# A change to a kernel

A Trainium2 kernel in raw Bass. Each change is traced through the code before it is run; then its result is given, and at the end why.

## The inputs

The reference program's inputs, by name, type and shape:

~~~text
x: float32 [16, 256, 256]
ctx_1024: float32 [16, 120, 256]
mask_BxSxS2_ik1: int32 [16, 256, 120]
L0_xattn_Wq: float32 [256, 256]
L0_xattn_Wkv: float32 [256, 512]
L0_ffn_W1: float32 [8, 256, 1024]
L0_ffn_b1: float32 [8, 1024]
L0_ffn_W2: float32 [8, 1024, 256]
L0_ffn_b2: float32 [8, 256]
L0_ffn_gate_W: float32 [256, 8]
L0_ffn_shared_W: float32 [256, 256]
L0_ffn_shared_b: float32 [256]
L0_ffn_gamma: float32 [256]
L0_ffn_beta: float32 [256]
L1_xattn_Wq: float32 [256, 256]
L1_xattn_Wk: float32 [256, 256]
L1_xattn_Wv: float32 [256, 256]
L1_ffn_weight: float32 [256, 256]
L1_ffn_bias: float32 [256]
~~~

## The kernel

This version passes the check below. Parts that the changes do not touch are left out, as marked.

~~~python
from collections import namedtuple
from contextlib import ExitStack
import numpy as np
import concourse.bass as bass
from concourse import mybir
from concourse.bass import IndirectOffsetOnAxis
F32 = mybir.dt.float32
BF16 = mybir.dt.bfloat16
I32 = mybir.dt.int32
U32 = mybir.dt.uint32
ALU = mybir.AluOpType
ACT = mybir.ActivationFunctionType
AX = mybir.AxisListType
P = 128
B, S, D = 16, 256, 256
TOK = B * S
TILES = TOK // P
# ... lines 18 to 26 left out
GROUPS = 4
# ... lines 28 to 45 left out
Routing = namedtuple("Routing", "constants fill_buckets choose exps count keep_count places put "
                                "table tile_row tile_expert RANKS s_put s_tab s_rk s_fill GT")
# ... lines 48 to 50 left out
def ge(eng, sem, value):
    if isinstance(value, int) and value <= 0:
        return
    eng.wait_ge(sem, value)
# ... lines 55 to 61 left out
def build(nc, x, ctx, mask, wq0, wkv0, w1, b1, w2, b2, gate_w, shared_w, shared_b, gamma, beta,
          wq1, wk1, wv1, ffn_w, ffn_b, out):
# ... lines 64 to 71 left out
    with outer:
# ... lines 73 to 95 left out
        routing = routing_phase(nc, sem, rows, logits,
# ... lines 97 to 99 left out
        attention = attention_phase(nc, sem, past, routing, starts, ident, logits,
# ... lines 101 to 103 left out
        second = dict(
            wv=late("c_wv", [P, KC, D]), wkq=late("c_wkq", [P, KC, D]),
            wdT=late("c_wdT", [P, KC, D]), gam=late("c_gamma", [P, D]), fb=late("c_fb", [P, D]),
            half=late("c_minus_half", [P, 2]),
            s_w=sem("c_attention_weights"), s_fw=sem("c_ffn_weight"), s_vec=sem("c_vectors"))
        experts = expert_phase(nc, sem, past, routing, starts, ident, w1_sb, w2_sb,
                               b1_rows, s_b12, b2, s_w1, s_w2, early,
                               bucket_d, xn2_d, shared_d, acc_d,
                               second, gamma, wq1, wk1, wv1, ffn_w, ffn_b)
        rows.close()
        weights.close()
        last = second_phase(nc, sem, past, ident, second, mask, x2_d, acc_d, ctx, out)
# ... lines 116 to 141 left out
def routing_phase(nc, sem, rows, logits, lent, bucket_d, xn2_d, acc_d):
    def sb(name, shape, dt=F32):
        return rows.enter_context(nc.sbuf_tensor(name, shape, dt))
    GT = TILES // GROUPS
    NL = SLOT_TILES - EARLY_TILES
    WIDE = [P, GT, E]
    RANGES = ((0, FIRST_TILES), (FIRST_TILES, EARLY_TILES), (EARLY_TILES, SLOT_TILES))
    for g, (n0, n1) in enumerate(RANGES[0:2]):
        assert 2 * (g + 1) * GT * P - E * (P - 1) > (n1 - 1) * P
# ... lines 151 to 154 left out
    base_b = [sb(f"r_base{g}", [P, GT + 1, E], BF16) for g in range(GROUPS)]
# ... lines 156 to 164 left out
    mx = sb("r_mx", [P, GT])
    pb = sb("r_probs", WIDE)
    sm = sb("r_sum", [P, GT])
    rest = sb("r_rest", WIDE)
    oh = [sb(f"r_choice{k}", WIDE) for k in range(2)]
    sel = sb("r_sel", [P, GT + 1, E], BF16)
    best = sb("r_best", [P, GT])
    tmp = sb("r_tmp", WIDE)
    pk = sb("r_pk", [P, 2, GT])
    rank = sb("r_rank", [P, GT + 1, E])
    posk = sb("r_posk", [P, GT, 2])
# ... lines 176 to 190 left out
    s_d = sem("r_vector_step")
    s_shift = sem("r_logits_less_max")
    s_exp = sem("r_exp")
    s_sel = sem("r_selection")
    s_w = sem("r_weights_ready")
    s_base = sem("r_base_ready")
    s_rank = sem("r_ranks_psum")
    s_rk = sem("r_ranks_kept")
    s_place = sem("r_places_ready")
    s_put = [sem(f"r_groups{2 * i}{2 * i + 1}_placed") for i in range(GROUPS // 2)]
    s_tab = sem("r_tables_ready")
    CONSTANTS = 19
    UNMADE = 4
    RANKS = (GT + 1) * E
    steps = [0]
    def over_e(a, n=GT):
        return a.unsqueeze(2).broadcast_to([P, n, E])
    def over_t(a, n):
        return a.unsqueeze(1).broadcast_to([P, n, E])
    made_of = [0]
    def constants(pool, part):
        def const(i):
            i.then_inc(s_c, 1)
            made_of[0] += 1
        def made():
            pool.wait_ge(s_c, made_of[0])
        if part == 0:
            const(pool.memset(ones_b[:], 1.0))
            const(pool.memset(before_b[:], 1.0))
            const(pool.memset(sel[:], 0.0))
            const(pool.memset(zero, 0.0))
            const(pool.memset(fill, 0.0))
            const(pool.memset(fill_end[:], 0.0))
            const(pool.iota(ints[:, 0:E], [[-1, E]], base=E, channel_multiplier=0))
        elif part == 1:
            made()
            const(pool.affine_select(out=before_b[:], in_=before_b[:], compare_op=ALU.is_gt,
                                     fill=0.0, base=0, pattern=[[1, P]], channel_multiplier=-1))
            const(pool.tensor_copy(down[:], ints[:, 0:E]))
            made()
            const(pool.tensor_scalar(first_row[:], down[:], -float(TOK), float(E * TOK), ALU.mult,
                                     ALU.add))
            const(pool.iota(ints[:], [[1, NL]], base=0, channel_multiplier=0))
            made()
            const(pool.tensor_scalar(base_b[0][:], over_t(first_row[:], GT + 1), 1.0 / P, None,
                                     ALU.mult))
            const(pool.tensor_copy(tile_no[:], ints[:]))
        elif part == 2:
            made()
            const(pool.iota(ints[:], [[P, NL]], base=0, channel_multiplier=1))
            made()
            const(pool.tensor_copy(row_no[:], ints[:]))
            const(pool.tensor_scalar(to_spare[:], tile_no[:], -float(P), float(E * TOK), ALU.mult,
                                     ALU.add))
            made()
        else:
            fill_i = fill.bitcast(I32).rearrange("p (a q) c -> p a q c", q=P)
            const(pool.iota(fill_i[:, :, :, 0], [[0, 2], [1, P]], base=TOK, channel_multiplier=0))
            const(pool.iota(fill_end[:].bitcast(I32)[:, 0:1], [[0, 1]], base=TOK,
                            channel_multiplier=1))
            const(pool.iota(pay[:].bitcast(I32)[:, :, :, 0], [[P, TILES], [0, 2]], base=0,
                            channel_multiplier=1))
            assert made_of[0] == CONSTANTS, made_of[0]
    def fill_buckets(sp, part):
        sp.wait_ge(s_c, CONSTANTS)
        if part == 0:
            sp.dma_start(bucket_d[0:E * TOK, :].rearrange("(p n) c -> p n c", p=P), fill
                         ).then_inc(s_fill, 16)
        elif part == 1:
            sp.dma_start(bucket_d[E * TOK:E * TOK + P, :], fill_end[:]).then_inc(s_fill, 16)
            sp.dma_start(acc_d[TOK:, :], zero).then_inc(s_fill, 16)
        else:
            late_rows = TOK - UNMADE * P
            sp.dma_start(xn2_d[late_rows:, :].rearrange("(n p) d -> p n d", p=P),
                         zero.unsqueeze(1).broadcast_to([P, UNMADE + SPARE // P, D])
                         ).then_inc(s_fill, 16)
    def done(dve, ins):
        ins.then_inc(s_d, 1)
        steps[0] += 1
        dve.wait_ge(s_d, steps[0])
    def choose(dve, g, part):
        lg = logits[:, g * GT * E:(g + 1) * GT * E].rearrange("p (t e) -> p t e", e=E)
        weight = pay[:, g * GT:(g + 1) * GT]
        if part == 0:
            if g == 0:
                dve.wait_ge(s_c, CONSTANTS)
            done(dve, dve.tensor_reduce(mx[:], lg, AX.X, ALU.max))
# ... lines 278 to 283 stand in the diff
        elif part in (2, 4):
            k = part // 2 - 1
            left = (pb, rest)[k]
            done(dve, dve.tensor_reduce(pk[:, k, :], left[:], AX.X, ALU.max))
            done(dve, dve.tensor_tensor(tmp[:], left[:], over_e(pk[:, k, :]), ALU.is_equal))
            done(dve, dve.tensor_tensor(tmp[:], tmp[:], over_t(down[:], GT), ALU.mult))
        elif part in (3, 5):
            k = part // 2 - 1
            done(dve, dve.tensor_reduce(best[:], tmp[:], AX.X, ALU.max))
            done(dve, dve.tensor_tensor(oh[k][:], tmp[:], over_e(best[:]), ALU.is_equal))
            if k == 0:
                done(dve, dve.scalar_tensor_tensor(out=rest[:], in0=oh[0][:], scalar=-4.0,
                                                   in1=pb[:], op0=ALU.mult, op1=ALU.add))
            else:
                ge(dve, s_rank, g)
                dve.tensor_tensor(sel[:, 0:GT], oh[0][:], oh[1][:], ALU.add).then_inc(s_sel, 1)
        elif part == 6:
            done(dve, dve.tensor_tensor(sm[:], pk[:, 0, :], pk[:, 1, :], ALU.add))
            done(dve, dve.reciprocal(sm[:], sm[:]))
            for k in range(2):
                dve.scalar_tensor_tensor(out=weight[:, :, k, 1], in0=pk[:, k, :], scalar=2.0,
                                         in1=sm[:], op0=ALU.mult, op1=ALU.mult).then_inc(s_w, 1)
        else:
            dve.wait_ge(s_sel, g + 1)
            done(dve, dve.tensor_reduce(total[:], sel[:, 0:GT].rearrange("p t e -> p e t"), AX.X,
                                        ALU.add))
            dve.tensor_tensor(base_b[g + 1][:], base_b[g][:], over_t(total[:], GT + 1), ALU.add
                              ).then_inc(s_base, 1)
    def exps(act, g):
        act.wait_ge(s_shift, g + 1)
        act.activation(pb[:], pb[:], ACT.Exp).then_inc(s_exp, 1)
    def count(pe, g, at):
        if g == 0:
            pe.wait_ge(s_c, CONSTANTS)
        else:
            pe.wait_ge(s_base, g)
        pe.wait_ge(s_sel, g + 1)
        flat = sel[:].rearrange("p t e -> p (t e)")
        pe.matmul(at, before_b[:], flat, start=True, stop=False, skip_group_check=True)
        pe.matmul(at, ones_b[:], base_b[g][:].rearrange("p t e -> p (t e)"), start=False, stop=False,
                  skip_group_check=True)
        for n in range(1, GT + 1):
            i = pe.matmul(at[:, n * E:RANKS], ones_b[:], flat[:, 0:RANKS - n * E], start=False,
                          stop=(n == GT), skip_group_check=True)
        i.then_inc(s_rank, 1)
    def keep_count(dve, g, at):
        dve.wait_ge(s_rank, g + 1)
        dve.tensor_copy(rank[:].rearrange("p t e -> p (t e)"), at).then_inc(s_rk, 1)
    def places(dve, g):
        dve.wait_ge(s_rk, g + 1)
        for k in range(2):
            done(dve, dve.tensor_tensor(tmp[:], rank[:, 0:GT], oh[k][:], ALU.mult))
            done(dve, dve.tensor_reduce(posk[:, :, k], tmp[:], AX.X, ALU.add))
        dve.tensor_copy(place[:, g * GT:(g + 1) * GT, :], posk[:]).then_inc(s_place, 1)
    def put(pool, t, k):
        g = t // GT
        pool.wait_ge(s_place, g + 1)
        pool.wait_ge(s_w, 2 * g + 2)
        pool.wait_ge(s_fill, 64)
        if g % 2 == 1 and (t % GT, k) == (0, 0):
            pool.wait_ge(s_put[g // 2], 16 * 2 * GT)
        pool.indirect_dma_start(bucket_d, IndirectOffsetOnAxis(place[:, t, k:k + 1], 0),
                                pay[:, t, k, :], None).then_inc(s_put[g // 2], 16)
    def table(dve, g, part):
        n0, n1 = RANGES[g]
        last_table = g == len(RANGES) - 1
        n = n1 - n0
        wide = [P, n, E]
        last, begin = nt[3], nt[2]
        if part == 0:
            if g == 0:
                dve.wait_ge(s_rk, 1)
                done(dve, dve.tensor_tensor(nt_i[:], rank[:, GT], first_row[:], ALU.subtract))
            else:
                dve.wait_ge(s_rk, GROUPS if last_table else g + 1)
                done(dve, dve.tensor_tensor(start[:], rank[:, GT], first_row[:], ALU.subtract))
                done(dve, dve.scalar_tensor_tensor(out=start[:], in0=taken[:], scalar=-float(P),
                                                   in1=start[:], op0=ALU.mult, op1=ALU.add))
                done(dve, dve.tensor_scalar(nt_i[:], start[:], float(P - 1) if last_table else 0.0, None,
                                            ALU.add))
# ... lines 364 to 401 left out
    return Routing(constants, fill_buckets, choose, exps, count, keep_count, places, put, table,
                   tile_row, tile_expert, RANKS, s_put, s_tab, s_rk, s_fill, GT)
def attention_phase(nc, sem, past, routing, starts, ident, logits, w1_sb, s_w1, w1, w2_sb, s_w2,
# ... lines 405 to 407 left out
    with st:
# ... lines 409 to 415 left out
        wq = sb("a_wq", [P, KC, D])
# ... lines 417 to 463 left out
        s_wq, s_wkv, s_wsg = (sem(f"a_{n}_loaded") for n in ("wq", "wkv", "wsg_shared_b_beta"))
# ... lines 465 to 512 left out
        GT = routing.GT
        B1_AT = 3
        FIRST_PUT = 9
        counts = M_ps[:, 512 - routing.RANKS:512]
# ... lines 517 to 522 left out
        def sync(sp):
# ... lines 524 to 540 left out
            def store_xn2(t):
# ... lines 542 to 544 left out
                if t == 2 * GT:
                    sp.wait_ge(routing.s_fill, 64)
# ... lines 547 to 565 left out
            def load_weights():
                sp.dma_start(wkv[:], wkv0.rearrange("(k p) n -> p k n", p=P)).then_inc(s_wkv, 16)
                sp.dma_start(wq[:], wq0.rearrange("(k p) n -> p k n", p=P)).then_inc(s_wq, 16)
# ... lines 569 to 574 left out
            for b in CYCLES:
# ... lines 576 to 594 left out
                if 4 <= b < 7:
                    routing.fill_buckets(sp, b - 4)
                for c in {B - 5: (0, 1), B - 4: (2, 3), B - 3: (4, 5)}.get(b, ()):
# ... lines 598 to 605 left out
        def gpsimd(pool):
# ... lines 607 to 677 left out
            def put_some(b, n):
                for _ in range(n if FIRST_PUT <= b else 0):
                    if placed[0] < 4 * GT:
                        routing.put(pool, placed[0] // 2, placed[0] % 2)
                        placed[0] += 1
            for b in CYCLES:
# ... lines 684 to 688 left out
                if 1 <= b < 5:
                    routing.constants(pool, b - 1)
# ... lines 691 to 699 left out
            assert placed[0] == 4 * GT
# ... lines 701 to 710 left out
        def tensor(pe):
# ... lines 712 to 745 left out
            def queries(b):
# ... lines 747 to 753 left out
                for m in range(KC):
                    for k in range(KC):
                        i = pe.matmul(q_ps[:, m, :], wq[:, k, m * P:(m + 1) * P],
# ... lines 757 to 844 left out
            for b in CYCLES:
# ... lines 846 to 855 left out
                if counted_in(b) is not None:
                    routing.count(pe, counted_in(b), counts)
# ... lines 858 to 886 left out
            starts["first"](pe, 0, 0)
            weigh(t, 3)
            shared_gate(t - 2)
            starts["first"](pe, 0, 1)
# ... lines 891 to 895 left out
            starts["first"](pe, 1, 0)
            starts["first"](pe, 1, 1)
            starts["rows"](pe, 2)
            turn_xn2(t)
            starts["second"](pe, 0)
            shared_gate(t)
        def vector(dve):
# ... lines 903 to 959 left out
            def keep_shared(t):
# ... lines 961 to 966 left out
                if t % 2 == 1 and counted_in((t + 3) // 2) is not None:
                    routing.keep_count(dve, counted_in((t + 3) // 2), counts)
# ... lines 969 to 972 left out
            def choose_some(b, late):
                g, step = group_step(b)
                if 0 <= g < 2 and (step, late) == (0, True):
                    dve.wait_ge(s_sg, (g + 1) * GT)
                    routing.choose(dve, g, 0)
                if 0 <= g < 2 and step > 0:
                    for part in {(1, False): (1,), (1, True): (2, 3), (2, False): (4,),
                                 (2, True): (5, 7), (3, False): (), (3, True): (6,)}[step, late]:
                        routing.choose(dve, g, part)
                    if (step, late) == (3, False):
                        routing.places(dve, g)
                for g, part in {(13, False): ((0, 1),), (13, True): ((0, 2),), (14, False): ((0, 3),),
                                (14, True): ((1, 0),), (15, False): ((1, 1),),
                                (15, True): ((1, 2),)}.get((b, late), ()):
                    routing.table(dve, g, part)
                if (b, late) == (9, False):
                    routing.table(dve, 0, 0)
# ... lines 990 to 1020 left out
            routing.table(dve, 1, 3)
# ... lines 1022 to 1024 left out
        def scalar(act):
# ... lines 1026 to 1096 left out
            for b in CYCLES:
# ... lines 1098 to 1100 left out
                if 0 <= g < 2 and step == 1:
                    routing.exps(act, g)
# ... lines 1103 to 1118 left out
                    starts["keep"](act, 0)
                keep_probs(t + 1, 2)
                normalise1(b + 2)
                keep_probs(t + 1, 3)
                keep_xn2T(t - 1)
                keep_context(b + 2)
                keep_oT(t + 1)
            t = TILES - 1
            starts["gelu"](act, 0, 0)
            starts["gelu"](act, 0, 1)
            keep_xn2T(t - 1)
            starts["keep"](act, 1)
            starts["gelu_chunk"](act, 0)
            starts["gelu"](act, 1, 0)
            starts["gelu"](act, 1, 1)
            starts["keep"](act, 2)
            keep_xn2T(t)
            starts["gelu_chunk"](act, 1)
        past["attention"] = ((s_sg, TILES), (s_x2b, TILES))
        past["projected"] = ((s_q, B), (s_xnT_p, B))
        past["scores_read"] = ((s_S, TILES), (s_sub, 2 * TILES))
        past["probs_turned"] = ((s_T_p, 4 * TILES),)
        past["rows_stored"] = tuple((s, 16 * B) for s in s_x2st + s_xn2st + s_shst)
        past["first_rows"] = tuple((s, 16 * GT) for s in s_xn2st)
        past["shared_rows"] = s_shst
        return Programs(sync, gpsimd, tensor, vector, scalar)
def expert_phase(nc, sem, past, routing, starts, ident, w1_sb, w2_sb, b1_rows, s_b12, b2, s_w1, s_w2,
                 early, bucket_d, xn2_d, shared_d, acc_d, second, gamma, wq1, wk1, wv1, ffn_w, ffn_b):
    st = ExitStack()
    with st:
        def sb(name, shape, dt=F32):
            return st.enter_context(nc.sbuf_tensor(name, shape, dt))
        def ps(name, shape, dt=F32):
            return st.enter_context(nc.psum_tensor(name, shape, dt))
        NS = SLOT_TILES
        AHEAD = 4
        FIRST_ADD = CHUNKS // 2 + 1
        KEPT_Y = FIRST_ADD + 2
        iw, xg, xT, b1T, b1c = (early[k] for k in ("iw", "xg", "xT", "b1T", "b1c"))
        PARTS = ((0, 4), (4, FIRST_TILES), (FIRST_TILES, 14), (14, 19), (19, EARLY_TILES),
                 (EARLY_TILES, 40), (40, NS))
        FULL = 5
        tile_expert, tile_row = routing.tile_expert, routing.tile_row
        b2_bc = sb("b_b2", [P, E * D])
        w1c = [sb(f"b_w1_{i}", [P, KC * HID]) for i in range(2)]
        hT = [sb(f"b_hiddenT{i}", [P, HID]) for i in range(2)]
        y = [sb(f"b_y{i}", [P, D]) for i in range(KEPT_Y)]
        spare = early["spare"]
        chunk = [spare[:, i * CHUNK:(i + 1) * CHUNK] for i in range(CHUNK_RING)]
        wk, wq, wkT, wqT, fw = (spare[:, i * KC * D:(i + 1) * KC * D]
                                .rearrange("p (k d) -> p k d", k=KC) for i in range(5))
        vq, mg = wq, wk
        am, sc, rsc = (spare[:, (CHUNK_RING - 1) * CHUNK + i * 2 * NB:
                             (CHUNK_RING - 1) * CHUNK + (i + 1) * 2 * NB] for i in range(3))
        H_ps = [ps(f"b_H{i}", [P, HID]) for i in range(2)]
        y_ps = [ps(f"b_Y{i}", [P, 2 * D]) for i in range(2)]
        x_ps = ps("b_xT", [P, 2 * D])
        pre_bank = ps("b_pre", [P, 2 * D])
        pre_ps = pre_bank[:].rearrange("p (k d) -> p k d", k=KC)
        counts = pre_bank[:, 0:routing.RANKS]
        s_iw = [sem(f"b_slots{i}_fetched") for i in range(3)]
        s_x = [sem(f"b_rows{i}_gathered") for i in range(AHEAD)]
        s_ch = [sem(f"b_chunk{i}_loaded") for i in range(CHUNK_RING)]
        s_cg = sem("b_chunk_gelu")
        s_cst = [sem(f"b_chunk_pairs{i}_stored") for i in range(2)]
        s_added = sem("b_y_added")
        s_b1_p = sem("b_b1T_psum")
        s_b1 = sem("b_b1T_ready")
        s_wc = sem("b_tile_weights")
        s_xT_p = sem("b_xT_psum")
        s_xT = sem("b_xT_ready")
        s_h_p = sem("b_hidden_psum")
        s_gelu = sem("b_hidden_ready")
        s_y_p = sem("b_y_psum")
        s_yb = sem("b_y_bias_ready")
        s_y = sem("b_y_ready")
        s_pre_p = sem("b_constants_psum")
        s_pre = sem("b_constants_kept")
        s_q = sem("b_quantise_step")
        s_fwd = sem("b_fwd_ready")
# ... lines 1199 to 1207 stand in the diff
            for n in range(1, NS):
                body(n, n % 2, n == NS - 1)
        def gathered(n):
            return 16 * (n // AHEAD) + 16
        def fetched(part):
            return 16 * sum(b - a for a, b in PARTS[part % 3:part + 1:3])
        def slots(sp, part):
            sp.wait_ge(routing.s_put[part >= FULL], 16 * 2 * routing.GT * (1 if part < 2 else 2))
            sp.wait_ge(routing.s_tab, 1 if part < 2 else 2 if part < FULL else 3)
            if part >= 3:
                sp.wait_ge(s_iw[part % 3], fetched(part - 3))
            for n in range(*PARTS[part]):
                row = sp.value_load(tile_row[0:1, n:n + 1], min_val=0, max_val=E * TOK)
                sp.dma_start(iw[:, n, :], bucket_d[bass.ds(row, P), :]).then_inc(s_iw[part % 3], 16)
        def slots_there(eng, n):
            for part, (a, b) in enumerate(PARTS):
                if a <= n < b:
                    eng.wait_ge(s_iw[part % 3], fetched(part))
        def chunks_stored(eng, c):
            eng.wait_ge(s_cst[c // 2 % 2], 32 * (c // 4) + 32)
        def all_chunks_stored(eng):
            chunks_stored(eng, CHUNKS - 3)
            chunks_stored(eng, CHUNKS - 1)
        def load_b2(sp):
            for s, value in past["projected"]:
                sp.wait_ge(s, value)
            sp.dma_start(b2_bc[:], b2.rearrange("e d -> (e d)").partition_broadcast(P)
                         ).then_inc(s_b12, 16)
        def load_chunk(sp, c):
            for s in past["shared_rows"]:
                sp.wait_ge(s, 16 * (c + 1))
            if c >= CHUNK_RING:
                chunks_stored(sp, c - CHUNK_RING)
            sp.dma_start(chunk[c % CHUNK_RING].rearrange("p (t d) -> p t d", d=D),
                         shared_d[c * CHUNK // D * P:(c + 1) * CHUNK // D * P, :]
                         .rearrange("(t p) d -> p t d", p=P)).then_inc(s_ch[c % CHUNK_RING], 16)
        def gelu_chunk(act, c):
            i = c % CHUNK_RING
            act.wait_ge(s_ch[i], 16 * (c // CHUNK_RING) + 16)
            act.activation(chunk[i], chunk[i], ACT.Gelu).then_inc(s_cg, 1)
        def sync(sp):
            def store_chunk(c):
                sp.wait_ge(s_cg, c + 1)
                sp.dma_start(acc_d[c * CHUNK // D * P:(c + 1) * CHUNK // D * P, :]
                             .rearrange("(t p) d -> p t d", p=P),
                             chunk[c % CHUNK_RING].rearrange("p (t d) -> p t d", d=D)
                             ).then_inc(s_cst[c // 2 % 2], 16)
            store_chunk(0)
            store_chunk(1)
            slots(sp, 2)
            load_chunk(sp, CHUNK_RING)
            load_chunk(sp, CHUNK_RING + 1)
            slots(sp, 3)
            for c in range(2, CHUNKS, 2):
                store_chunk(c)
                store_chunk(c + 1)
                for later in range(c + CHUNK_RING, min(c + 2 + CHUNK_RING, CHUNKS)):
# ... lines 1265 to 1276 stand in the diff
                slots(sp, part)
            for dst, src in ((second["gam"], gamma), (second["fb"], ffn_b)):
                sp.dma_start(dst[:], src.partition_broadcast(P)).then_inc(second["s_vec"], 16)
        def gather(pool, n):
            if n == 0:
                for s, value in past["first_rows"]:
                    pool.wait_ge(s, value)
            if n == EARLY_TILES:
                for s, value in past["rows_stored"]:
                    pool.wait_ge(s, value)
            slots_there(pool, n)
            ge(pool, s_xT_p, n - AHEAD + 1)
            pool.indirect_dma_start(xg[n % AHEAD][:], None, xn2_d,
                                    IndirectOffsetOnAxis(iw[:].bitcast(I32)[:, n, 0:1], 0)
                                    ).then_inc(s_x[n % AHEAD], 16)
        def gpsimd(pool):
            def scatter(n):
                ge(pool, s_added, 16 * n)
                if n == 0:
                    all_chunks_stored(pool)
                pool.wait_ge(s_y, n + 1)
                pool.indirect_dma_start(acc_d, IndirectOffsetOnAxis(iw[:].bitcast(I32)[:, n, 0:1], 0),
                                        y[n % KEPT_Y][:], None, bounds_check=TOK + SPARE - 1,
                                        oob_is_err=True, compute_op=ALU.add
                                        ).then_inc(s_added, 16)
            def scatters_at(n):
                return 0 if n < FIRST_ADD else 2 if n >= EXTRA_ADD and n % 4 == 0 else 1
            added = 0
            for n in range(1, NS):
# ... lines 1306 to 1315 stand in the diff
                    if added < n:
                        scatter(added)
                        added += 1
                for t, k in puts[2:4]:
                    routing.put(pool, t, k)
                if n == EARLY_TILES:
                    pool.memset(second["half"][:], -0.5)
            assert added == NS - 1
            scatter(NS - 1)
        def rows_ps(n):
            return H_ps[1][:, 0:D] if n < 2 else x_ps[:, 0:D]
        def turn_b1(pe, at):
            pe.wait_ge(s_b12, 16)
            pe.transpose(at, b1_rows[:], ident[0:E * HB, 0:E * HB]).then_inc(s_b1_p, 1)
        def keep_b1(dve, at):
            dve.wait_ge(s_b1_p, 1)
            dve.tensor_copy(b1T[:], at).then_inc(s_b1, 1)
        def turn_rows(pe, n):
            pe.wait_ge(s_x[n % AHEAD], gathered(n))
            ge(pe, s_xT, n)
            if n == 0:
                for s, value in past["scores_read"]:
                    pe.wait_ge(s, value)
            for k in range(KC):
                j = pe.transpose(rows_ps(n)[:, k * P:(k + 1) * P], xg[n % AHEAD][:, k * P:(k + 1) * P],
                                 ident[:])
            j.then_inc(s_xT_p, 1)
        def first_product(pe, n, part):
            i = n % 2
            pe.wait_ge(s_xT, n + 1)
            pe.wait_ge(s_wc, n + 1)
            ge(pe, s_gelu, 2 * n - 3 + part)
            for c in range(part * HB // 2, (part + 1) * HB // 2):
                for k in range(KC):
                    j = pe.matmul(H_ps[i][:, c * P:(c + 1) * P],
                                  w1c[i][:, k * HID + c * P:k * HID + (c + 1) * P],
                                  xT[:, k * P:(k + 1) * P],
                                  start=(k == 0), stop=(k == KC - 1))
            j.then_inc(s_h_p, 1)
        def expert_of(eng, n):
            for table, at in ((1, 0), (2, FIRST_TILES), (3, EARLY_TILES)):
                if n == at:
                    eng.wait_ge(routing.s_tab, table)
            return eng.value_load(tile_expert[0:1, n:n + 1], min_val=0, max_val=E - 1)
        def second_product(pe, n):
            i = n % 2
            e = expert_of(pe, n)
            if n == 0:
                pe.wait_ge(s_w2, 16 * B)
            ge(pe, s_yb, n - 1)
            for c in range(HB):
                if c % (HB // 2) == 0:
                    pe.wait_ge(s_gelu, 2 * n + 1 + c // (HB // 2))
                j = pe.matmul(y_ps[i][:, 0:D], hT[i][:, c * P:(c + 1) * P],
                              w2_sb[:, bass.ds(e * (HB * D) + c * D, D)],
                              start=(c == 0), stop=(c == HB - 1))
            j.then_inc(s_y_p, 1)
        def tensor(pe):
            def turn_weights(src):
                for m in range(KC):
                    for k in range(KC):
                        j = pe.transpose(pre_ps[:, m, k * P:(k + 1) * P],
                                         src[:, k, m * P:(m + 1) * P], ident[:])
                j.then_inc(s_pre_p, 1)
            def weights_product():
                pe.wait_ge(s_pre, WQT)
                for k in range(KC):
                    for m in range(KC):
                        j = pe.matmul(pre_ps[:, k, :], wkT[:, m, k * P:(k + 1) * P],
                                      wqT[:, m, :], start=(m == 0), stop=(m == KC - 1))
                j.then_inc(s_pre_p, 1)
            def turn_ffn_weight():
                pe.wait_ge(s_fwd, 1)
                pe.wait_ge(s_pre, WKQ)
                for k in range(KC):
                    for u in range(2):
                        j = pe.transpose(pre_ps[:, k, u * P:(u + 1) * P],
                                         fw[:, u, k * P:(k + 1) * P], ident[:])
                j.then_inc(s_pre_p, 1)
            def body(n, i, last):
# ... lines 1396 to 1400 left out
                if n in COUNT_AT:
                    for s, value in past["attention"]:
                        pe.wait_ge(s, value)
                    ge(pe, routing.s_rk, COUNT_AT[n])
                    routing.count(pe, COUNT_AT[n], counts)
                if n == CONST_AT:
                    pe.wait_ge(second["s_w"], 48)
                    pe.wait_ge(routing.s_rk, GROUPS)
                    turn_weights(wk)
                if n == CONST_AT + 1:
                    pe.wait_ge(s_pre, WKT)
                    turn_weights(wq)
                if n == CONST_AT + 2:
                    weights_product()
                if n == CONST_AT + 6:
                    turn_ffn_weight()
                second_product(pe, n)
            tiles(body)
        def tile_weights(dve, n):
            i = n % 2
            if n == 0:
                dve.wait_ge(s_w1, 16 * B)
                dve.wait_ge(s_b1, 1)
                for s, value in past["scores_read"]:
                    dve.wait_ge(s, value)
            if n == 1:
                for s, value in past["probs_turned"]:
                    dve.wait_ge(s, value)
            e = expert_of(dve, n)
            ge(dve, s_gelu, 2 * n - 2)
            dve.tensor_copy(w1c[i][:], w1_sb[:, bass.ds(e * (KC * HID), KC * HID)])
            dve.tensor_copy(b1c[i][:], b1T[:, bass.ds(e * HB, HB)]).then_inc(s_wc, 1)
        def finish(dve, n):
            e = expert_of(dve, n)
            if n == 0:
                dve.wait_ge(s_b12, 32)
            if n == 2:
                for s, value in past["attention"] + past["rows_stored"]:
                    dve.wait_ge(s, value)
            dve.wait_ge(s_y_p, n + 1)
            ge(dve, s_added, 16 * (n - KEPT_Y + 1))
            j = n % KEPT_Y
            dve.tensor_tensor(y[j][:], y_ps[n % 2][:, 0:D], b2_bc[:, bass.ds(e * D, D)],
                              ALU.add).then_inc(s_yb, 1)
            slots_there(dve, n)
            dve.wait_ge(s_yb, n + 1)
            dve.tensor_scalar(y[j][:], y[j][:], iw[:, n, 1:2], None, ALU.mult
                              ).then_inc(s_y, 1)
        def vector(dve):
            steps = [0]
            def done(ins):
                ins.then_inc(s_q, 1)
                steps[0] += 1
                dve.wait_ge(s_q, steps[0])
            def blocks(a):
                return a.rearrange("p u (g c) -> p (u g) c", c=BLK)
            def per_block(a):
                return a[:].unsqueeze(2).broadcast_to([P, 2 * NB, BLK])
            def quantise_weight(part):
                if part == 0:
                    dve.wait_ge(second["s_fw"], 16)
                    dve.wait_ge(s_pre_p, WQT)
                    done(dve.tensor_reduce(am[:], blocks(fw), AX.X, ALU.max,
                                           apply_absolute_value=True))
                    done(dve.tensor_scalar(sc[:], am[:], 1.0 / QMAX, TINY, ALU.mult, ALU.max))
                    done(dve.reciprocal(rsc[:], sc[:]))
                    done(dve.tensor_tensor(blocks(vq), blocks(fw), per_block(rsc), ALU.mult))
                elif part == 1:
                    done(dve.tensor_scalar(mg.bitcast(U32), vq.bitcast(U32), 0x7F800000,
                                           None, ALU.bitwise_and))
                    done(dve.tensor_scalar(mg, mg, 1.0, ROUND3, ALU.max, ALU.mult))
                    done(dve.scalar_tensor_tensor(out=vq, in0=vq, scalar=TIE, in1=mg,
                                                  op0=ALU.add, op1=ALU.add))
                else:
                    done(dve.tensor_tensor(vq, vq, mg, ALU.subtract))
                    dve.tensor_tensor(blocks(fw), blocks(vq), per_block(sc), ALU.mult
                                      ).then_inc(s_fwd, 1)
            def body(n, i, last):
                if n < NS - 2:
                    tile_weights(dve, n + 2)
                finish(dve, n)
                if n in PLACE_AT:
                    routing.keep_count(dve, PLACE_AT[n], counts)
                    routing.places(dve, PLACE_AT[n])
                if n == 1:
# ... lines 1486 to 1495 stand in the diff
                if CONST_AT + 2 <= n <= CONST_AT + 4:
                    quantise_weight(n - CONST_AT - 2)
            tiles(body)
        def gelu(act, n, part):
            i = n % 2
            ge(act, s_y_p, n - 1)
            act.wait_ge(s_wc, n + 1)
            act.wait_ge(s_h_p, 2 * n + 1 + part)
            for c in range(part * HB // 2, (part + 1) * HB // 2):
                j = act.activation(hT[i][:, c * P:(c + 1) * P], H_ps[i][:, c * P:(c + 1) * P],
                                   ACT.Gelu, bias=b1c[i][:, c:c + 1])
            j.then_inc(s_gelu, 1)
        def keep_rowsT(act, n):
            act.wait_ge(s_xT_p, n + 1)
            ge(act, s_h_p, 2 * n)
            act.copy(xT[:], rows_ps(n)).then_inc(s_xT, 1)
        def scalar(act):
            def body(n, i, last):
                if not last:
                    gelu(act, n + 1, 0)
# ... lines 1516 to 1522 stand in the diff
                if n == CONST_AT:
                    act.wait_ge(s_pre_p, WKT)
                    act.copy(wkT, pre_ps).then_inc(s_pre, 1)
                if n == CONST_AT + 1:
                    act.wait_ge(s_pre_p, WQT)
                    act.copy(wqT, pre_ps).then_inc(s_pre, 1)
                if n == CONST_AT + 2:
                    act.wait_ge(s_pre_p, WKQ)
                    act.copy(second["wkq"][:], pre_ps).then_inc(s_pre, 1)
                if n == CONST_AT + 6:
                    act.wait_ge(s_pre_p, WDT)
                    act.copy(second["wdT"][:], pre_ps)
            tiles(body)
        past["w1_free"] = ((s_wc, NS),)
        past["experts"] = ((s_y_p, NS), (s_y, NS))
        past["added"] = ((s_added, 16 * NS),)
        starts.update(load_b2=load_b2, second=second_product, finish=finish, load_chunk=load_chunk, gelu_chunk=gelu_chunk, slots=slots, gather=gather, b1=turn_b1, keep_b1=keep_b1, rows=turn_rows,
                      first=first_product, weights=tile_weights, keep=keep_rowsT, gelu=gelu)
        return Programs(sync, gpsimd, tensor, vector, scalar)
def second_phase(nc, sem, past, ident, second, mask, x2_d, acc_d, ctx, out):
    st = ExitStack()
    with st:
        def sb(name, shape, dt=F32):
            return st.enter_context(nc.sbuf_tensor(name, shape, dt))
        def ps(name, shape, dt=F32):
            return st.enter_context(nc.psum_tensor(name, shape, dt))
        T2 = [P, 2, D]
        CTX_RING = 8
        wv, wkq, wdT, gam, fb, half = (
            second[k] for k in ("wv", "wkq", "wdT", "gam", "fb", "half"))
        def ring(name, shape, dt=F32, n=RING):
            return [sb(f"{name}{i}", shape, dt) for i in range(n)]
        ctx_t, ctxT = ring("c_ctx", [P, D], n=CTX_RING), ring("c_ctxT", [P, KC, CTX], n=2)
        gT, vv = ring("c_gT", [P, KC, CTX], n=B), ring("c_v", [P, D], n=B)
        bound = sb("c_bound", [P, B, 2, CTX])
        x2, acc = ring("c_x2_", T2), ring("c_acc", T2)
        cen, x3, xn3 = ring("c_centred", T2, n=2), ring("c_x3_", T2), ring("c_xn3_", T2, n=2)
        xnT = ring("c_xnT", [P, KC, S], n=2)
        z, pr = ring("c_z", [P, 2, CTX], n=2), ring("c_probs", [P, 2, CTX], n=2)
        nmax, psum_, rs = (ring("c_nmax", [P, 2], n=2), ring("c_prob_sum", [P, 2], n=2),
                           ring("c_rs", [P, 2], n=2))
        pT = ring("c_probsT", [P, 2, P], n=2)
        x4, xn4 = ring("c_x4_", T2, n=2), ring("c_xn4_", T2, n=2)
        am, sc, rsc = (ring("c_amax", [P, 2 * NB], n=2), ring("c_scale", [P, 2 * NB], n=2),
                       ring("c_rscale", [P, 2 * NB], n=2))
        vq, q8 = ring("c_vq", T2, n=2), ring("c_q8_", T2, FP8, n=2)
        xd, xdT = ring("c_xd", T2, n=2), ring("c_xdT", [P, 2, KC, P], n=2)
        o = ring("c_out", T2, n=2)
        tie = sb("c_tie", [P, 1])
        class Norm:
            def __init__(self, name, eps):
                self.eps = eps
                self.bn = ring(f"c_{name}_bn", [P, 2, 6], n=2)
                self.mv = ring(f"c_{name}_mv", [P, 2, 2], n=2)
                self.ve = ring(f"c_{name}_ve", [P, 2], n=2)
                self.rstd = ring(f"c_{name}_rstd", [P, 2], n=2)
                self.nm = ring(f"c_{name}_nm", [P, 2], n=2)
                self.nb = ring(f"c_{name}_nb", [P, 2], n=2)
                self.s_st = sem(f"c_{name}_stats")
                self.s_r = sem(f"c_{name}_rstd")
            def variance(self, n):
                return 2 * n + 2
            def inverse(self, n):
                return (2 if self is NA else 3) * n + 2
        NA, N3, N4 = Norm("acc", 4 * EPS), Norm("x3", EPS), Norm("x4", EPS)
        xnT_ps = ps("c_xnT_ps", [P, KC, S])
        ctxT_bank = ps("c_ctxT_ps", [P, 512])
        ctxT_ps = ctxT_bank[:, 0:KC * CTX].rearrange("p (k c) -> p k c", k=KC)
        v_bank = ps("c_v_ps", [P, 512])
        v_ps = v_bank[0:CTX, 0:D]
        g_bank = ps("c_g_ps", [P, 512])
        g_ps = g_bank[:, 0:KC * CTX].rearrange("p (k c) -> p k c", k=KC)
        zp_ps = ps("c_zp_ps", [P, 512])
        z_ps = zp_ps[:, 0:2 * CTX].rearrange("p (u c) -> p u c", u=2)
        pT_ps = zp_ps[0:CTX, 256:512].rearrange("p (u n) -> p u n", u=2)
        o_ps = ps("c_o_ps", T2)
        xdT_ps = ps("c_xdT_ps", [P, 2, KC, P])
        f_ps = ps("c_f_ps", T2)
        s_acc_in = [sem(f"c_acc{i}_loaded") for i in range(RING)]
        s_x2_in = [sem(f"c_x2{i}_loaded") for i in range(RING)]
# ... lines 1603 to 1733 left out
        def vector(dve):
            def stats(g, src, n):
# ... lines 1736 to 1738 left out
                for u in range(2):
                    j = dve.bn_stats(g.bn[i][:, u, :], src[:, u, :])
# ... lines 1741 to 1825 left out
            def bounds(part):
                at = bound[:, 4 * part:4 * part + 4]
                dve.wait_ge(s_mk, 16)
                dve.tensor_scalar(at, at.bitcast(I32), 0.0, KEPT, ALU.not_equal, ALU.mult
                                  ).then_inc(s_bd, 1)
                dve.wait_ge(s_bd, 2 * part + 1)
                dve.tensor_scalar(at, at, MASKED, None, ALU.add).then_inc(s_bd, 1)
            for part in range(B // 4):
                bounds(part)
            dve.wait_ge(second["s_vec"], 32)
# ... lines 1836 to 1844 left out
        def scalar(act):
            def normalise(g, dst, src, n, done):
                i = n % 2
                act.wait_ge(g.s_r, g.inverse(n) + 1)
                for u in range(2):
                    j = act.activation(dst[i][:, u, :], src[n % len(src)][:, u, :], ACT.Identity,
# ... lines 1851 to 1917 left out
            def lay_bias(n):
                if not exists(n):
                    return
                if n == 0:
                    act.wait_ge(second["s_vec"], 32)
# ... lines 1923 to 1948 left out
        def tensor(pe):
# ... lines 1950 to 2002 left out
            def values(n):
                pe.wait_ge(s_ctxT, n + 1)
                ge(pe, s_v, n)
                for k in range(KC):
                    j = pe.matmul(v_ps, ctxT[n % 2][:, k, :], wv[:, k, :],
# ... lines 2008 to 2083 left out
~~~

## The check

Each version is built for the chip and then run in the instruction-level simulator with its race detector on. The run must end, and the outputs must be finite and agree with the reference within bounds. A version can fail by a data race, a semaphore race, a deadlock, NaN or inf, wrong values, a read of memory that it has not written, or a refusal by the build. The simulator fills memory that was never written with NaN and refuses most reads of bytes that still belong to an earlier tile.

## Change 1, to the kernel above

~~~diff
--- before.py
+++ after.py
@@ -278,6 +278,7 @@
             dve.tensor_tensor(pb[:], lg, over_e(mx[:]), ALU.subtract).then_inc(s_shift, 1)
         elif part == 1:
             dve.wait_ge(s_exp, g + 1)
+            ge(dve, s_w, 2 * g)
             done(dve, dve.tensor_reduce(sm[:], pb[:], AX.X, ALU.add))
             done(dve, dve.reciprocal(sm[:], sm[:]))
             done(dve, dve.tensor_tensor(pb[:], pb[:], over_e(sm[:]), ALU.mult))
@@ -1199,9 +1200,9 @@
         WKT, WQT, WKQ, WDT = 1, 2, 3, 4
         CONST_AT = 11
         THIRD, LAST = GROUPS - 2, GROUPS - 1
-        COUNT_AT = {5: THIRD, 9: LAST}
-        PLACE_AT = {5: THIRD, 9: LAST}
-        PUT_AT = {6: THIRD, 10: LAST}
+        COUNT_AT = {4: THIRD, 6: LAST}
+        PLACE_AT = {4: THIRD, 6: LAST}
+        PUT_AT = {THIRD: (5, 4), LAST: (9, 3)}
         TABLE_AT = 10
         EXTRA_ADD = 16
         def tiles(body):
@@ -1265,12 +1266,14 @@
                     load_chunk(sp, later)
                 if c == 2:
                     slots(sp, 4)
-            all_chunks_stored(sp)
             for s, value in past["attention"] + past["rows_stored"]:
                 sp.wait_ge(s, value)
-            for dst, src in ((wk, wk1), (wq, wq1), (second["wv"][:], wv1)):
+            all_chunks_stored(sp)
+            for n, dst, src in ((8, wk, wk1), (9, wq, wq1), (10, second["wv"][:], wv1)):
+                sp.wait_ge(s_yb, n)
                 sp.dma_start(dst, src.rearrange("(k p) n -> p k n", p=P)
                              ).then_inc(second["s_w"], 16)
+            sp.wait_ge(s_yb, 11)
             sp.dma_start(fw, ffn_w.rearrange("(u p) d -> p u d", p=P)
                          ).then_inc(second["s_fw"], 16)
             for part in range(FULL, len(PARTS)):
@@ -1306,10 +1309,10 @@
                 if n + AHEAD - 1 < NS:
                     gather(pool, n + AHEAD - 1)
                 puts = []
-                for at, g in PUT_AT.items():
-                    if at <= n < at + 4:
-                        first = g * routing.GT + 2 * (n - at)
-                        puts = [(first + j // 2, j % 2) for j in range(4)]
+                for g, (at, each) in PUT_AT.items():
+                    if n >= at:
+                        puts += [(g * routing.GT + j // 2, j % 2) for j in
+                                 range(each * (n - at), min(each * (n - at + 1), 2 * routing.GT))]
                 for t, k in puts[0:2]:
                     routing.put(pool, t, k)
                 for s in range(scatters_at(n)):
@@ -1486,10 +1489,10 @@
                     for s, value in past["attention"]:
                         dve.wait_ge(s, value)
                 for g, part in {1: ((THIRD, 0),), 2: ((THIRD, 1), (THIRD, 2), (THIRD, 3)),
-                                3: ((THIRD, 4), (THIRD, 5), (THIRD, 7)),
-                                4: ((THIRD, 6), (LAST, 0)), 5: ((LAST, 1),),
-                                6: ((LAST, 2), (LAST, 3)), 7: ((LAST, 4), (LAST, 5)),
-                                8: ((LAST, 6),)}.get(n, ()):
+                                3: ((THIRD, 4), (THIRD, 5), (THIRD, 7), (LAST, 0)),
+                                4: ((THIRD, 6), (LAST, 1), (LAST, 2)),
+                                5: ((LAST, 3), (LAST, 4), (LAST, 5)),
+                                6: ((LAST, 6),)}.get(n, ()):
                     routing.choose(dve, g, part)
                 if TABLE_AT <= n < TABLE_AT + 4:
                     routing.table(dve, 2, n - TABLE_AT)
@@ -1516,7 +1519,7 @@
                     gelu(act, n + 1, 1)
                 if n + 2 < NS:
                     keep_rowsT(act, n + 2)
-                if n in (2, 5):
+                if n in (2, 4):
                     routing.exps(act, THIRD if n == 2 else LAST)
                 for c in range(2 * n, min(2 * n + 2, CHUNKS)):
                     gelu_chunk(act, c)
~~~

### Trace

1. Hunks in order.
 - `choose` part 1 gains `ge(dve, s_w, 2 * g)`; it touches semaphore `s_w`, and guards `sm` and `pk`.
 - `COUNT_AT`/`PLACE_AT` move from 5, 9 to 4, 6; they touch `pre_bank`, `rank`, `posk`, `place`. `PUT_AT` becomes group to (start, puts per trip).
 - In `sync`, the attention and chunk waits swap order, and each weight load waits on `s_yb` 8, 9, 10, 11; buffers `wk`, `wq`, `wv`, `fw`.
 - The pool loop builds `puts` from the new map; `place`, `pay`, `bucket_d`, `s_put[1]`.
 - The vector schedule brings LAST's parts earlier: part 0 at n=3, 1 and 2 at n=4, 3 to 5 at n=5, 6 at n=6; buffers `mx`, `pb`, `sm`, `pk`, `tmp`, `best`, `oh`, `rest`, `sel`, `pay`.
 - ACT runs `exps(LAST)` at n=4 rather than 5; `pb`, `s_exp`.

2. The new wait: can it be unsatisfiable? For g=0 `ge` returns without a wait. For g=1 it wants 2, the two increments of group 0's part 6, placed at `(3, True)`. `choose_some` takes one (g, step) per b, and group 1's part 1 belongs to a later step. For g=2 it wants 4, from group 1's part 6 in attention. For g=3 it wants 6; at n=4 the list reads `(THIRD, 6), (LAST, 1), (LAST, 2)`, so the increments are issued ahead of the wait on the same queue. Only DVE increments `s_w`. `group_step` itself is left out.

3. Scratch reuse around n=3 and n=4. Does LAST part 0 at n=3 destroy something THIRD still needs? It writes `mx` and `pb`. THIRD reads `pb` in parts 1 to 3, the last being the `rest` computation under `done` at n=2; part 4 reads `rest`. THIRD's reader of `mx` signals `s_shift`, ACT's exp follows it, and THIRD part 1 waited for `s_exp` 3. Both are free.
 LAST part 1 writes `sm` directly after THIRD part 6, whose two final instructions read `sm` and `pk` and signal only `s_w`. The Trainium skill's VectorE page warns that issue order alone does not make dependent accesses safe without a semaphore. The added wait for 6 covers both instructions, and also covers part 2's write of `pk[:, 0, :]`.

4. `tmp`, `oh`, `rank`. At n=4 the order is `finish`, `keep_count(2)`, `places(2)`, then the choose parts. `places(2)` reads `rank`, `oh[0]`, `oh[1]`, `tmp`, each under `done`. LAST part 2 writes `tmp` afterwards, part 3 writes `oh[0]` at n=5, part 5 reads `oh[1]` at n=5 after part 5's own write. The `place` copy reads `posk` with only `s_place`; many later DVE instructions have been waited for through `s_d` before `places(3)` rewrites `posk` at n=6, and VectorE's queue is strict FIFO. At n=6 `keep_count(3)` overwrites `rank` only after `places(2)` ended; table 2 reads `rank` at n=10, after `s_rk` 4.

5. `sel` and `base_b`. PE `count(2)` at n=4 waits `s_base` 2 and `s_sel` 3; the latter comes from THIRD part 5 at DVE n=3. LAST part 5 at DVE n=5 rewrites `sel` after `ge(dve, s_rank, g)`, i.e. `s_rank` 3, which the last matmul of `count(2)` raises. `base_b[3]` is written by THIRD part 7 at n=3 with `s_base` to 3; `count(3)` at n=6 waits for 3, and for `s_sel` 4 from n=5.

6. PSUM. Both counts use `pre_bank`. `count(3)` waits `s_rk` 3, thus `keep_count(2)` has read the bank before `start=True` writes it again. `count(2)` waits past["attention"] and, through `s_sel` 3, DVE's `finish(2)`, which waited for attention and stored rows. The next user of the bank, `turn_weights(wk)` at n=11, waits `s_rk` 4. No bank conflict is visible.

7. Can n=4 deadlock? DVE n=4 waits `s_rank` 3, raised before `second_product(4)` on PE; PE's count needs only DVE n=3. LAST part 1 waits `s_exp` 4: ACT n=4 must pass `gelu(5, 0/1)` and `keep_rowsT(6)`. These need `s_wc` 6 (`tile_weights(5)`, DVE n=3), `s_h_p` 12 and `s_xT_p` 7 from PE, and row gather 6, issued by pool at n=3. The PE lines 1396 to 1400 are left out; the printed waits of `first_product(5)` ask for `s_wc` 6 and `s_gelu` 8, neither from DVE n=4. `exps(LAST)` needs `s_shift` 4 from DVE n=3. No cycle. At n=6, `keep_count(3)` needs PE n=6, whose count needs DVE n=5. No cycle either.

8. The put map, GT=8, 16 puts a group. THIRD (5, 4): n=5 gives j 0..3, n=8 gives 12..15, n=9 gives `range(16, 16)`, empty. LAST (9, 3): n=9 gives 0..2, n=13 gives 12..14, n=14 gives `range(15, 16)`, n=15 gives `range(18, 16)`, empty. At most four per trip, and the slices `[0:2]` and `[2:4]` consume them all; 32 puts in total. LAST's first has (t % GT, k) = (0, 0) and waits `s_put[1]` 256, exactly THIRD's total. The final 512 is what `slots` asks for `part >= FULL`.
 Operands: THIRD's put at n=5 waits `s_place` 3 and `s_w` 6 (DVE n=4); LAST's at n=9 waits 4 and 8 (DVE n=6). DVE then writes other columns of `place` and `pay`.

9. Do puts at n=5 collide with `slots` reads of `bucket_d`? Parts 2 to 4 wait only `s_put[0]`. Their tiles lie in ranges asserted full after the first two groups, so third-group rows land elsewhere. Puts moving one trip earlier do not change the rows. The table arithmetic is partly left out, but its inputs are unchanged.

10. The sync hunk. `s_yb` 8..11 means finish(7)..finish(10). Could those need these loads? PE first waits `s_w` 48 at n=11, before `second_product(11)`; the third load needs finish(9). `quantise_weight(0)` at DVE n=13 waits `s_fw`, which needs finish(10). The parts behind, `slots` 5 and 6, are fetched for tiles from EARLY_TILES on; their puts end at pool n=14 and table 2 at DVE n=13, while gathers for that range come after part 4, which begins at tile 19 and has already been issued. `finish(10)` asks `s_added` only if KEPT_Y is at most 10; such scatters depend on chunk stores, issued by sync before these waits. So no circle.
 Is `spare` free? `all_chunks_stored` still precedes every load, and the attention and rows waits still precede the `wv` load. `s_yb` has a single incrementing engine, so no foreign increment can satisfy the wait.

11. Weighing. Everything added is an earlier issue slot with its waits still adjoining. The riskiest new access is LAST part 1 overwriting `sm` (and part 2 `pk`) right behind THIRD part 6; `ge(dve, s_w, 2 * g)` closes it. What remains is the unseen PE order and table code. The forecast is that the version passes.

Verdict before the run: it passes the check (chance of passing: 90 in 100).

### Result

The version passed the check. It also gave the right result on a Trainium2 chip.

## Why change 1 passed

A near version failed with a data race:

~~~text
RaceCondition: Single-core race (core 0)
WRITE(r_sum) without proper synchronization with prior op READ(r_sum) which is DVE instruction #574, but this WRITE is only synchronized with DVE instructions through #572.
Prior Instruction I-15596 : DVE TensorScalarPtr out=[dt.float32@r_pay_set+67:[[128, 128], [4, 8]]] in=[dt.float32@r_pk_set+8:[[16, 128], [1, 8]], 2, dt.float32@r_sum_set:[[8, 128], [1, 8]]] op0=AluOpType.mult reverse0=False op1=AluOpType.mult reverse1=False apply_transpose=False is_tensor_scalar_addr=False is_scalar_tensor_tensor=True is_tensor_tensor_scan=False negate_second_output=False  update:S[r_weights_ready]++1
[cut]
~~~

From that version to this one:

~~~diff
--- before.py
+++ after.py
@@ -279,4 +279,5 @@
         elif part == 1:
             dve.wait_ge(s_exp, g + 1)
+            ge(dve, s_w, 2 * g)
             done(dve, dve.tensor_reduce(sm[:], pb[:], AX.X, ALU.add))
             done(dve, dve.reciprocal(sm[:], sm[:]))
~~~

The tightest place is DVE's n=4 list, `4: ((THIRD, 6), (LAST, 1), (LAST, 2))`. THIRD's part 6 ends with two `scalar_tensor_tensor` instructions that read `sm` and `pk` and signal only `s_w`. LAST's part 1 then writes `sm` with `dve.tensor_reduce(sm[:], pb[:], AX.X, ALU.add)`. `ge(dve, s_w, 2 * g)` asks for 6 there, which the second of those instructions completes.

The near version lacks only that line. Its message names the reader: output at `r_pay_set+67`, where 67 = 16·4 + 1·2 + 1, so tile 16, k = 1, the second weight of THIRD. That is #574, while the write is synchronized only through #572, likely part 6's `reciprocal`, the last `done` before the pair. The writing instruction is cut from the message; LAST's `tensor_reduce` is the likely one. `s_exp` orders DVE with ACT's exp, not with part 6.

Before the change, `(THIRD, 6), (LAST, 0)` stood at n=4 and `(LAST, 1)` at n=5. The `done` on LAST's `mx` reduction, issued after part 6, supplied the missing wait.

The deciding rule comes from the message: DVE issue order does not order a write after an earlier read. The Trainium skill's VectorE page measures stale read-after-write, not this write-after-read; whether the near version errs on a chip is not run.

The trace in hindsight. Step 3 decided it: it named the overwrite of `sm` straight behind THIRD part 6 and closed it with the added wait for 6, the very pair the near version's message points to.

One sentence is false, without bearing on the verdict: step 11 says that everything added is an earlier issue slot, but LAST's sixteenth put moves from n=13 to n=14, and the weight loads gain later waits on `s_yb`.

The put map (16 puts a group, last trips n=8 and n=14), the waits 256 and 512, and finish(7) to finish(10) all recount.

Step 2 rested on the left-out `group_step`, step 7 on left-out PE lines, step 9 on left-out table code, and step 10 on the unprinted size of `KEPT_Y`. The passing run, with a right result on the chip, settles those doubts for this version: no circle, no collision in `bucket_d`.

To carry over. When a schedule change brings a stage that rewrites shared scratch directly behind the last readers of it on VectorE, check that a wait covers those readers' own semaphore, and which intervening `done` used to cover them.
